# A change to a kernel

A Trainium2 kernel in raw Bass. Each change is traced through the code before it is run; then its result is given, and at the end why.

## The inputs

The reference program's inputs, by name, type and shape:

~~~text
L0_attn_x: float32 [2, 2048, 512]
L0_attn_conv_w: float32 [512, 1, 4]
L0_attn_conv_b: float32 [512]
L0_attn_xproj_w: float32 [160, 512]
L0_attn_dtproj_w: float32 [512, 128]
L0_attn_dtproj_b: float32 [512]
L0_attn_A_log: float32 [512, 16]
L0_attn_D_param: float32 [512]
L0_ffn_wg: float32 [512, 8]
L0_ffn_fc1_w: float32 [8, 512, 2048]
L0_ffn_fc1_b: float32 [8, 2048]
L0_ffn_fc2_w: float32 [8, 2048, 512]
L0_ffn_fc2_b: float32 [8, 512]
~~~

## The kernel

This version passes the check below. Parts that the changes do not touch are left out, as marked.

~~~python
from contextlib import ExitStack
import numpy as np
import concourse.bass as bass
from concourse import mybir
F32 = mybir.dt.float32
F32R = mybir.dt.float32r
I32 = mybir.dt.int32
ALU = mybir.AluOpType
ACT = mybir.ActivationFunctionType
AX = mybir.AxisListType.X
ds = bass.ds
P = 128
B, T, D = 2, 2048, 512
S = B * T
KT = D // P
N = 16
TAPS = 4
R = 128
E, HID = 8, 2048
CAP = 2 * S // E
CH = 512
NCH = S // CH
CPB = T // CH
TPC = CH // P
NT = S // P
TILES = CAP // P
QH = 512
NQ = HID // QH
HT = QH // P
HALO = TAPS - 1
EPS = 1e-5
TRASH = E * CAP
NPQ = N // NQ
TPP = 2
NP = NT // TPP
C_TAP, C_CONVB, C_DTB, C_ALOG = 0, TAPS, TAPS + 1, TAPS + 2
class Scratch:
    def __init__(self, nc):
        def dram(name, shape):
            return nc.dram_tensor(name, shape, F32).ap()
        self.xn = dram("xn_rows", (S, D))
        self.slots = dram("slot_table", (E * CAP + 2 * S, 2))
        self.y = dram("moe_rows", (S + CAP, D))
        self.delta = dram("delta_chunks", (NCH, P, KT, CH))
        self.u = dram("u_chunks", (NCH, P, KT, CH))
        self.b = dram("b_chunks", (NCH, N, CH))
        self.s = dram("s_rows", (S, D))
def memory(nc, ctx):
    def sb(name, shape, dt=F32):
        return ctx.enter_context(nc.sbuf_tensor(name, shape, dt))
    def psum(name, shape):
        return ctx.enter_context(nc.psum_tensor(name, shape, F32))
    def sems(prefix, names):
        return {n: ctx.enter_context(nc.semaphore(prefix + n)) for n in names.split()}
    return sb, psum, sems
def apart(eng, sem):
    eng.sem_inc(sem, 1)
def front(nc, a, dr, keep):
    with ExitStack() as ctx:
        sb, psum, sems = memory(nc, ctx)
        VT = KT - 1
        ident, tri, ones = keep["ident"], sb("f_tri", [P, P]), sb("f_ones", [P, P])
        wg = sb("wg_sb", [P, KT, E])
        xprojT = sb("xprojT_sb", [P, KT, R + 2 * N])
        dtprojT = sb("dtprojT_sb", [P, D])
        chan = sb("chan_sb", [P, KT, C_ALOG + N])
        rev, reset = sb("rev_sb", [P, NT, E]), sb("reset_sb", [P, E, NT])
        tokens = sb("tokens_sb", [P, 3, NT])
        mhalf = sb("mhalf_sb", [P, TPC])
        vacant = sb("vacant_sb", [P, E, TILES, 2])
        filled = sb("filled_sb", [P, E, TILES, 2])
        xin = [keep["got"][:], keep["s_acc"][:], keep["raw"][:].rearrange("p (j d) -> p j d", d=D)]
        RING = len(xin)
        xn = sb("xn_sb", [P, 2, TPC, D])
        stats = sb("stats_sb", [P, 2, TPC, 6])
        moments = sb("moments_sb", [P, 2, TPC, 2])
# ... lines 77 to 86 left out
        back = sb("back_sb", [P, KT, CH])
        u_now = xn
        rt = [sb(f"rt{i}", [P, NT, E]) for i in range(4)]
        mask = [sb(f"mask{s}", [P, NT, E]) for s in range(2)]
# ... lines 91 to 102 left out
        s_ = sems("f_", """early consts x_in0 x_in1 x_in2 xn_out0 xn_out1 cleared stats moments power normed xT xT_copied
            lgT lgT_copied lg lg_copied route shifted exped diag conv_pe masks counted tallied placed defaults scattered table
            indexed halo taps silu proj dtin bc_rows b_out0 b_out1 dt dt_read absz expz
            lnz rounded dropped soft delta u_done delta_out u_out0 u_out1 neg_a ct ct_copied first_rows first_weight
            pe_at act_at dve_at sp_at pool_at""")
        early = ((ident, "ident"), (mhalf, "mhalf"), (wg, "wg"))
        consts = ((chan, "chan"), (tri, "tri"), (ones, "ones"), (rev, "rev"),
                  (reset, "reset"), (tokens, "tokens"), (xprojT, "xprojT"), (dtprojT, "dtprojT"),
                  (vacant, "vacant"), (keep["b1"], "fc1_b"), (keep["going"], "going"))
        HALVES = (slice(0, KT // 2), slice(KT // 2, KT))
        def copied(ch):
            return KT * ch + sum((c + 1) % CPB != 0 for c in range(ch))
        block = ctx.enter_context(nc.Block())
        @block.sync
        def _(sp):
            def load(ch):
                if ch >= RING:
                    sp.wait_ge(s_["normed"], ch - RING + 1)
                sp.dma_start(xin[ch % RING], a["x"][ch]).then_inc(s_[f"x_in{ch % RING}"], 16)
            def store(ch):
                sp.wait_ge(s_["normed"], ch + 1)
                sp.dma_start(dr.xn[ch * CH:(ch + 1) * CH].rearrange("(j p) d -> p j d", p=P), xn[:, ch % 2]).then_inc(s_[f"xn_out{ch % 2}"], 16)
            load(0)
            for dst, src in early:
                sp.dma_start(dst[:], a[src]).then_inc(s_["early"], 16)
            for ch in range(1, RING):
                load(ch)
            for dst, src in consts:
                sp.dma_start(dst[:], a[src]).then_inc(s_["consts"], 16)
            for ch in range(NCH):
                if ch + RING < NCH:
                    load(ch + RING)
                store(ch)
            sp.wait_ge(s_["consts"], 16 * len(consts))
            sp.dma_start(dr.slots[0:TRASH].rearrange("(e p j) k -> p e j k", p=P, j=TILES), vacant[:]).then_inc(s_["defaults"], 16)
            sp.dma_start(keep["raw"][:], a["w1"][0]).then_inc(s_["first_weight"], 16)
            def store_du(ch):
                sp.wait_ge(s_["delta"], 2 * ch + 2)
                apart(sp, s_["sp_at"])
                sp.dma_start(dr.delta[ch], ln[:]).then_inc(s_["delta_out"], 16)
                for n, h in enumerate(HALVES):
                    sp.wait_ge(s_["u_done"], 2 * ch + n + 1)
                    apart(sp, s_["sp_at"])
                    sp.dma_start(dr.u[ch, :, h], u_now[:, ch % 2, h]).then_inc(s_[f"u_out{ch % 2}"], 16)
            for ch in range(NCH):
                store_du(ch)
# ... lines 149 to 155 left out
        def _(pe):
            pe.wait_ge(s_["early"], 16 * len(early))
            def turn(ch):
                pe.wait_ge(s_["normed"], ch + 1)
                if ch > 0:
                    pe.wait_ge(s_["xT_copied"], copied(ch))
                for kt in range(KT):
                    for j in range(TPC):
                        mm = pe.transpose(pT[:, kt, j * P:(j + 1) * P], xn[:, ch % 2, j, kt * P:(kt + 1) * P], ident[:])
                    mm.then_inc(s_["xT"], 1)
            def logits_T(ch):
                pe.wait_ge(s_["xT_copied"], copied(ch) + KT)
                if ch > 0:
                    pe.wait_ge(s_["lgT_copied"], ch)
                for kt in range(KT):
                    mm = pe.matmul(pX[0:E, 0, :], wg[:, kt, :], xnT[:, ch, kt, HALO:], start=(kt == 0), stop=(kt == KT - 1))
                mm.then_inc(s_["lgT"], 1)
            def turn_logits(ch):
                pe.wait_ge(s_["lgT_copied"], ch + 1)
                if ch > 0:
                    pe.wait_ge(s_["lg_copied"], ch)
                for j in range(TPC):
                    mm = pe.transpose(pX[:, 1, j * E:(j + 1) * E], lgT[:, j * P:(j + 1) * P], ident[0:E, 0:E])
                mm.then_inc(s_["lg"], 1)
            def convolve(ch):
                if ch >= 2:
                    pe.wait_ge(s_["silu"], KT * (ch - 1))
                for k in range(TAPS):
                    mm = pe.matmul(pC[:, ch % 2, :], diag[:, k, :], xnT[:, ch, VT, HALO - k:HALO - k + CH],
                                   start=(k == 0), stop=(k == TAPS - 1))
                mm.then_inc(s_["conv_pe"], 1)
            def project(ch):
# ... lines 188 to 193 left out
                for kt in range(KT):
                    pe.wait_ge(s_["silu"], KT * ch + kt + 1)
                    xs = xnT[:, ch, kt, HALO:]
                    pe.matmul(pX[:, 0, :], xprojT[:, kt, 0:R], xs, start=(kt == 0), stop=(kt == KT - 1))
                    mm = pe.matmul(pX[0:2 * N, 1, :], xprojT[:, kt, R:], xs, start=(kt == 0), stop=(kt == KT - 1))
                mm.then_inc(s_["proj"], 1)
            def turn_c(ch):
                pe.wait_ge(s_["bc_rows"], ch + 1)
                apart(pe, s_["pe_at"])
                for tb in range(TPC):
                    mm = pe.transpose(pX[:, 1, tb * 2 * N:(tb + 1) * 2 * N], bcrows[:, ch % 2, tb * P:(tb + 1) * P], ident[0:2 * N, 0:2 * N])
                mm.then_inc(s_["ct"], 1)
            def widen_dt(ch):
                pe.wait_ge(s_["dtin"], ch + 1)
                for kt in range(KT):
                    if ch > 0:
                        pe.wait_ge(s_["dt_read"], KT * (ch - 1) + kt + 1)
                    pe.matmul(pT[:, kt, :], dtprojT[:, kt * P:(kt + 1) * P], dtin[:], start=True, stop=True).then_inc(s_["dt"], 1)
            def count(s):
                pe.wait_ge(s_["masks"], s + 1)
                for k, w in enumerate((tri, ones)):
                    mm = pe.matmul(pT[:, s, k * NT * E:(k + 1) * NT * E], w[:], mask[s][:].rearrange("p t e -> p (t e)"), start=True, stop=True)
                mm.then_inc(s_["counted"], 1)
# ... lines 217 to 241 left out
        def _(act):
            def copy_xT(ch):
                for kt in range(KT):
                    act.wait_ge(s_["xT"], KT * ch + kt + 1)
                    act.activation(xnT[:, ch, kt, HALO:], pT[:, kt, :], ACT.Copy).then_inc(s_["xT_copied"], 1)
                if (ch + 1) % CPB != 0:
                    act.activation(xnT[:, ch + 1, :, 0:HALO], pT[:, :, CH - HALO:], ACT.Copy).then_inc(s_["xT_copied"], 1)
            def copy_lgT(ch):
                act.wait_ge(s_["lgT"], ch + 1)
                if ch > 0:
                    act.wait_ge(s_["lg"], ch)
                act.activation(lgT[:], pX[0:E, 0, :], ACT.Copy).then_inc(s_["lgT_copied"], 1)
            def copy_lg(ch):
                act.wait_ge(s_["lg"], ch + 1)
                act.activation(logits[:, TPC * ch:TPC * (ch + 1), :], pX[:, 1, 0:TPC * E].rearrange("p (j e) -> p j e", e=E), ACT.Copy).then_inc(s_["lg_copied"], 1)
# ... lines 257 to 264 left out
            def warm_silu():
                act.activation(warm[:, 1:2], warm[:, 0:1], ACT.Silu)
            def silu(ch):
                for kt in range(VT):
                    act.wait_ge(s_["taps"], VT * (TAPS * ch + HALO) + kt + 1)
                    apart(act, s_["act_at"])
                    act.activation(xnT[:, ch, kt, HALO:], conv[:, ch % 2, kt, :], ACT.Silu).then_inc(s_["silu"], 1)
                act.wait_ge(s_["conv_pe"], ch + 1)
                apart(act, s_["act_at"])
                act.activation(xnT[:, ch, VT, HALO:], pC[:, ch % 2, :], ACT.Silu, bias=chan[:, VT, C_CONVB:C_CONVB + 1]).then_inc(s_["silu"], 1)
            def copy_projection(ch):
                act.wait_ge(s_["proj"], ch + 1)
                if ch > 0:
                    act.wait_ge(s_["dt"], KT * ch)
                act.activation(dtin[:], pX[:, 0, :], ACT.Copy).then_inc(s_["dtin"], 1)
                if ch >= 2:
                    act.wait_ge(s_[f"b_out{ch % 2}"], 16 * (ch // 2))
                act.activation(bcrows[:, ch % 2, :], pX[0:2 * N, 1, :], ACT.Copy).then_inc(s_["bc_rows"], 1)
            def store_b(ch):
                act.wait_ge(s_["bc_rows"], ch + 1)
                act.dma_start(dr.b[ch], bcrows[0:N, ch % 2, :]).then_inc(s_[f"b_out{ch % 2}"], 16)
            def copy_ct(ch):
                act.wait_ge(s_["ct"], ch + 1)
                apart(act, s_["act_at"])
                act.activation(keep["ct"][:, TPC * ch:TPC * (ch + 1), :], pX[:, 1, 0:TPC * 2 * N].rearrange("p (j n) -> p j n", n=2 * N)[:, :, N:], ACT.Copy).then_inc(s_["ct_copied"], 1)
            def copy_z(ch):
                if ch >= 2:
                    act.wait_ge(s_["soft"], 2 * (ch - 1))
                for kt in range(KT):
                    act.wait_ge(s_["dt"], KT * ch + kt + 1)
                    act.activation(z[:, ch % 2, kt, :], pT[:, kt, :], ACT.Identity, bias=chan[:, kt, C_DTB:C_DTB + 1]).then_inc(s_["dt_read"], 1)
# ... lines 296 to 336 left out
        def _(pool):
            pool.wait_ge(s_["early"], 16 * len(early))
            def power(ch):
                pool.wait_ge(s_["moments"], ch + 1)
                apart(pool, s_["pool_at"])
                pool.tensor_tensor(keep["rstd"][:, ch, :], moments[:, ch % 2, :, 1], mhalf[:], ALU.pow).then_inc(s_["power"], 1)
                pool.tensor_copy(keep["mean"][:, ch, :], moments[:, ch % 2, :, 0]).then_inc(s_["power"], 1)
# ... lines 344 to 356 left out
            pool.wait_ge(s_["scattered"], 16 * 2 * NT)
            pool.dma_start(filled[:], dr.slots[0:TRASH].rearrange("(e p j) k -> p e j k", p=P, j=TILES)).then_inc(s_["table"], 16)
            pool.wait_ge(s_["table"], 16)
            apart(pool, s_["pool_at"])
# ... lines 361 to 374 left out
        def _(dve):
# ... lines 376 to 397 left out
            def norm(ch):
                u, v = ch % RING, ch % 2
                dve.wait_ge(s_["power"], 2 * ch + 1)
                if ch >= 2:
                    dve.wait_ge(s_[f"xn_out{v}"], 16 * (ch // 2))
                    dve.wait_ge(s_["xT"], KT * (ch - 1))
                for j in range(TPC):
                    op = dve.tensor_scalar(xn[:, v, j, :], xin[u][:, j, :], moments[:, v, j, 0:1], keep["rstd"][:, ch, j:j + 1],
                                           ALU.subtract, ALU.mult)
                op.then_inc(s_["normed"], 1)
# ... lines 408 to 415 left out
            def convolve(ch):
                if ch >= 2:
                    dve.wait_ge(s_["silu"], KT * (ch - 2) + VT)
                dve.wait_ge(s_["xT_copied"], copied(ch) + VT)
                for k in range(TAPS):
# ... lines 421 to 434 left out
            def link(op):
                chain[0] += 1
                op.then_inc(s_["route"], 1)
                dve.wait_ge(s_["route"], chain[0])
            def wide(x):
                return x[:].unsqueeze(2).to_broadcast([P, NT, E])
# ... lines 441 to 461 left out
            for s in range(2):
                link(dve.tensor_tensor(entry[:, s, :, 1], best[s][:], c1[:], ALU.mult))
                link(dve.tensor_copy(entry[:, s, :, 0], tokens[:, 0, :]))
            for s in range(2):
# ... lines 466 to 469 left out
                link(dve.tensor_tensor_scan(incl[s][:].rearrange("p e t -> p (e t)"), reset[:].rearrange("p e t -> p (e t)"),
                                            tot[:].rearrange("p e t -> p (e t)"), 0.0, ALU.mult, ALU.add))
                link(dve.tensor_tensor(excl[:], incl[s][:], tot[:], ALU.subtract))
                if s == 1:
                    link(dve.tensor_tensor(excl[:], excl[:], incl[0][:, :, NT - 1:NT].to_broadcast([P, E, NT]), ALU.add))
                link(dve.tensor_tensor(rt[0][:], within[:], excl[:].rearrange("p e t -> p t e"), ALU.add))
                link(dve.tensor_tensor(rt[0][:], rt[0][:], mask[s][:], ALU.mult))
                link(dve.tensor_reduce(c0[:], rt[0][:], AX, ALU.add))
                link(dve.tensor_scalar(c1[:], pick[s][:], -float(CAP), float(E * CAP - 1), ALU.mult, ALU.add))
                link(dve.tensor_tensor(c1[:], c1[:], c0[:], ALU.add))
                link(dve.tensor_scalar(c2[:], c0[:], float(CAP), None, ALU.is_le))
                link(dve.tensor_tensor(c1[:], c1[:], tokens[:, 1 + s, :], ALU.subtract))
                link(dve.tensor_tensor(c1[:], c1[:], c2[:], ALU.mult))
                link(dve.tensor_tensor(c1[:], c1[:], tokens[:, 1 + s, :], ALU.add))
                link(dve.tensor_copy(place[:, s, :], c1[:]))
                dve.sem_inc(s_["placed"], 1)
            dve.wait_ge(s_["neg_a"], 1)
            link(dve.tensor_scalar(keep["neg_a"][:], keep["neg_a"][:], -1.0, None, ALU.mult))
            def soft(ch):
                zc = z[:, ch % 2]
# ... lines 490 to 504 left out
                if ch >= 2:
                    dve.wait_ge(s_[f"u_out{ch % 2}"], 32 * (ch // 2))
                else:
                    dve.wait_ge(s_[f"xn_out{ch}"], 16 * NCH // 2)
                for n, h in enumerate(HALVES):
                    dve.wait_ge(s_["delta"], 2 * ch + n + 1)
                    dve.tensor_tensor(u_now[:, ch % 2, h], ln[:, h], xnT[:, ch, h, HALO:], ALU.mult).then_inc(s_["u_done"], 1)
            convolve(2)
            soft(0)
# ... lines 514 to 517 left out
                soft(ch)
def main_loop(nc, a, dr, keep, out):
    with ExitStack() as ctx:
        sb, psum, sems = memory(nc, ctx)
        with ExitStack() as room:
            late = room.enter_context(nc.sbuf_tensor("late_rows", [P, 12, TPC, D], F32))
        xTh, xTl = sb("xTh", [P, KT, CAP], F32R), sb("xTl", [P, KT, CAP], F32R)
        w1h, w1l = sb("w1h", [P, KT, QH], F32R), sb("w1l", [P, KT, QH], F32R)
        hh, hl = sb("hh", [P, 2, HT, 512], F32R), sb("hl", [P, 2, HT, 512], F32R)
        w2h, w2l = sb("w2h", [P, HT, D], F32R), sb("w2l", [P, HT, D], F32R)
        raw, got, s_acc, ident = keep["raw"], keep["got"], keep["s_acc"], keep["ident"]
        part = sb("part", [P, TILES, D])
        b2 = sb("b2_sb", [P, D])
        row_now = sb("row_now", [P, TILES], I32)
        add_now = sb("add_now", [P, TILES], I32)
        u, delta = sb("u_sb", [P, KT, CH]), sb("delta_sb", [P, KT, CH])
        abuf = sb("a_sb", [P, NPQ, KT, CH])
        ub = sb("ub_sb", [P, 2, 2, CH])
        brow = sb("brow_sb", [P, 2, CH])
        state = sb("state", [P, N * KT])
        warm = sb("warm", [P, 2])
        d_row, zeros = sb("d_row", [P, D]), sb("zeros", [P, D])
        pm = psum("pm", [P, 4, 512])
        pt = psum("pt", [P, 4, 512])
        s_ = sems("m_", """raw_in w_hi w_lo x_got0 x_got1 x_got2 x_got3 x_turned x_hi x_lo l1 gelu h_free l2
            acc_free exp h_turned summed bmul scan b_in0 b_in1 d_in u_in0 u_in1 s_out0 s_out1 s_out2 s_out3
            b2_in staged add_staged added0 added1 cleared biased carried act_at dve_at pool_at sp_at
            d_row zeroed skip_in0 skip_in1 skip_in2 skip_in3 skipped silu gated sum out
            """ + " ".join(f"x_chunk{c} s_chunk{c} y_part{2 * c} y_part{2 * c + 1}" for c in range(NCH)))
        block = ctx.enter_context(nc.Block())
        x_rows = [got[:], raw[:].rearrange("p (j d) -> p j d", d=D)] + [late[:, c] for c in range(6)]
        s_rows = [delta[:], u[:]] + [late[:, c] for c in (6, 8, 7, 9, 10)] + [s_acc[:]]
        y_rows = ([abuf[:, m] for m in range(NPQ)] + [part[:, 0:TPC, :], part[:, TPC:, :]] +
                  [late[:, 11], ub[:].rearrange("p h k d -> p (h k) d")])
        LAST = NQ * NCH
        ROWS = (S + CAP) // 8
        def half(rows, p):
            return rows[p // 2][:, TPP * (p % 2):TPP * (p % 2 + 1), :]
        STEPS = 16
        LAG = 4
        GROUPS = STEPS * NQ
        LATE = 6
        def groups(e, q, s):
            return GROUPS * e + STEPS * q + s - LAG
        def bank(s, last):
            return s % 4 if not last or s < 8 else 2 * (s - 8) % 4
        def chunks(eng, body):
            body(0)
            with eng.Fori(1, NCH - 1) as e:
                body(e)
            body(NCH - 1)
        def begins(e):
            return isinstance(e, int) and e == 0
        def ends(e):
            return isinstance(e, int) and e == NCH - 1
        def quarters(e, eng, quarter):
            quarter(e * NQ, 0, True, False)
            with eng.Fori(1, NQ - 1) as q:
                quarter(e * NQ + q, q, False, False)
            quarter(e * NQ + NQ - 1, NQ - 1, False, not ends(e))
        @block.sync
        def _(sp):
            sp.sem_inc(s_["raw_in"], 16)
            sp.dma_start(d_row[:], a["D"].to_broadcast([P, D])).then_inc(s_["d_row"], 16)
            def load_x(c):
                sp.dma_start(x_rows[c], a["x"][c]).then_inc(s_[f"x_chunk{c}"], 16)
            def chunk(e):
                def load_b(it, q, m):
                    sp.wait_ge(s_["bmul"], 8 * it + 2 * m + 2)
                    src = dr.b[ds(e, 1)].rearrange("o n t -> n (o t)")[ds(NPQ * q + m, 1)]
                    sp.dma_start(brow[:, m % 2], src.to_broadcast([P, CH])).then_inc(s_[f"b_in{m % 2}"], 16)
                def weights(it, which):
                    sp.wait_ge(s_["w_lo"], 2 * it + which + 1)
                    sp.wait_ge(s_["w_hi"], 2 * it + which + 1)
                    src = a["w1" if which == 0 else "w2"][ds(it, 1)].rearrange("o p f -> p (o f)")
                    sp.dma_start(raw[:], src).then_inc(s_["raw_in"], 16)
                def load_u(h):
                    sp.wait_ge(s_["bmul"], 8 * NQ * e + 3 + h)
                    sp.dma_start(u[:, 2 * h:2 * h + 2], dr.u[ds(e, 1), :, 2 * h:2 * h + 2, :].rearrange("o p k t -> p (o k) t")).then_inc(s_[f"u_in{h}"], 16)
                def store_s(tb):
                    sp.wait_ge(s_["summed"], GROUPS * e - LAG + 5 + tb)
                    apart(sp, s_["sp_at"])
                    sp.dma_start(dr.s[ds((e - 1) * CH + tb * P, P)], s_acc[:, tb, :]).then_inc(s_[f"s_out{tb}"], 16)
                def load_skip(tb):
                    if begins(e):
                        sp.wait_ge(s_["x_turned"], TPC + tb + 5)
                    else:
                        sp.wait_ge(s_[f"s_out{tb}"], 16 * e)
                    sp.dma_start(s_acc[:, tb, :], dr.xn[ds(e * CH + tb * P, P)]).then_inc(s_[f"skip_in{tb}"], 16)
                def quarter(it, q, first, last):
                    if not (first and begins(e)):
                        weights(it, 0)
                    if first:
                        sp.wait_ge(s_["exp"], 8 * NQ * e + 1)
                        sp.dma_start(delta[:], dr.delta[ds(e, 1)].rearrange("o p k t -> p (o k) t")).then_inc(s_["d_in"], 16)
                        load_u(0)
                    load_b(it, q, 0)
                    if first:
                        load_u(1)
                        sp.wait_ge(s_["biased"], TILES * e + 1)
                        sp.dma_start(b2[:], a["fc2_b"][ds(e, 1)].to_broadcast([P, D])).then_inc(s_["b2_in"], 16)
                    weights(it, 1)
                    load_b(it, q, 1)
                    if first:
                        for pair in ((0, 1), (2, 3)):
                            if not begins(e):
                                for tb in pair:
                                    store_s(tb)
                            if pair[0] == 0:
                                for tb in pair:
                                    load_skip(tb)
                    for m in range(2, NPQ):
                        load_b(it, q, m)
                        if first and m == 2:
                            for tb in (2, 3):
                                load_skip(tb)
                        if begins(e):
                            sp.wait_ge(s_["cleared"], 3)
                            sp.dma_start(dr.y[ds((2 * q + m - 2) * ROWS, ROWS)].rearrange("(r p) d -> p r d", p=P),
                                         zeros[:].unsqueeze(1).to_broadcast([P, ROWS // P, D])).then_inc(s_["zeroed"], 16)
                    if first and ends(e):
                        sp.wait_ge(s_["x_turned"], TILES * NCH + 4)
                        load_x(0)
                quarters(e, sp, quarter)
            chunks(sp, chunk)
            def load_s(c):
                sp.dma_start(s_rows[c], dr.s[c * CH:(c + 1) * CH].rearrange("(j p) d -> p j d", p=P)).then_inc(s_[f"s_chunk{c}"], 16)
            def load_y(p):
                rows = slice(p * TPP * P, (p + 1) * TPP * P)
                sp.dma_start(half(y_rows, p), dr.y[rows].rearrange("(j p) d -> p j d", p=P)).then_inc(s_[f"y_part{p}"], 16)
            def store(p):
                sp.wait_ge(s_["sum"], p + 1)
                sp.dma_start(out[p].rearrange("(j p) d -> p j d", p=P), half(x_rows, p)).then_inc(s_["out"], 16)
            for tb in range(TPC):
                sp.wait_ge(s_[f"s_out{tb}"], 16 * (NCH - 1))
            sp.wait_ge(s_["exp"], 8 * LAST + 1)
            load_s(0)
            sp.wait_ge(s_["w_lo"], 2 * LAST + 1)
            sp.wait_ge(s_["w_hi"], 2 * LAST + 1)
            load_x(1)
            sp.wait_ge(s_["l1"], 8 * LAST + 1)
            for c in range(2, NCH):
                load_x(c)
            sp.wait_ge(s_["bmul"], 8 * LAST + 4)
            load_s(1)
            sp.wait_ge(s_["l2"], 8 * LAST - 3)
            for c in (2, 3):
                load_s(c)
            sp.wait_ge(s_["l2"], 8 * LAST + 1)
            for c in (4, 5, 6):
                load_s(c)
# ... lines 669 to 678 left out
        def _(pe):
            for name, credits in (("x_turned", 4), ("l1", 1), ("l2", 1)):
                pe.sem_inc(s_[name], credits)
            def three(out, stat, mov, start, stop):
                (sh, sl), (mh, ml) = stat, mov
                pe.matmul(out, sl, mh, start=start, stop=False)
                pe.matmul(out, sh, ml, start=False, stop=False)
                return pe.matmul(out, sh, mh, start=False, stop=stop)
            def turn_x(e, t, out):
                if not begins(e):
                    pe.wait_ge(s_[f"x_got{t % 4}"], 16 * (2 * (e - 1) + t // 4) + 16)
                rows = s_acc if begins(e) and t >= TPC else got
                for kt in range(KT):
                    mm = pe.transpose(out[:, kt * P:(kt + 1) * P], rows[:, t % 4, kt * P:(kt + 1) * P], ident[:])
                mm.then_inc(s_["x_turned"], 1)
            def turn_h(e, q, s, first, last):
                m, tb = (s - LAG) // 4 % NPQ, (s - LAG) % 4
                g = groups(e, q, s)
                if tb == 0:
                    pe.wait_ge(s_["scan"], 8 * (e * NQ + q) + 2 * ((s - LAG) // 4) + 4)
                if first and s < 4:
                    if s % 2 == 0:
                        pe.wait_ge(s_["summed"], groups(e, q, -2 + s // 2) + 5)
                    else:
                        pe.wait_ge(s_["x_lo"], TILES * e + 6 + s // 2 + 3)
                elif last and s >= 8:
                    pe.wait_ge(s_["summed"], groups(e, q, 4 + 2 * (s - 8) if s < 10 else s - 2) + 5)
                else:
                    pe.wait_ge(s_["summed"], g + 1)
                for kt in range(KT):
                    mm = pe.transpose(pt[:, bank(s, last), kt * P:(kt + 1) * P], abuf[:, m, kt, tb * P:(tb + 1) * P], ident[:])
                mm.then_inc(s_["h_turned"], 1)
            for t in range(TILES):
                turn_x(0, t, pm[:, t, :] if t < TPC else pt[:, t - TPC, :])
            def chunk(e):
                def quarter(it, q, first, last):
                    def step(s):
                        if not (first and begins(e) and s < LAG):
                            turn_h(e, q, s, first, last)
                    pe.wait_ge(s_["w_lo"], 2 * it + 2)
                    for s in range(8):
                        g, j = s // 4, s % 4
                        if first and j == 0:
                            pe.wait_ge(s_["x_lo"], TILES * e + 4 * g + 6)
                        if s < 4:
                            pe.wait_ge(s_["acc_free"], 8 * it + s + 5)
                        else:
                            pe.wait_ge(s_["h_free"], 8 * it + s - 3)
                        for kt in range(KT):
                            w = (w1h[:, kt, j * P:(j + 1) * P], w1l[:, kt, j * P:(j + 1) * P])
                            x = (xTh[:, kt, g * 512:(g + 1) * 512], xTl[:, kt, g * 512:(g + 1) * 512])
                            mm = three(pm[:, j, :], w, x, kt == 0, kt == KT - 1)
                        mm.then_inc(s_["l1"], 1)
                        step(s)
                    pe.wait_ge(s_["w_lo"], 2 * it + 3)
                    for t in range(TILES):
                        g, c = t // 4, (t % 4) * P
                        if t < 4:
                            pe.wait_ge(s_["h_free"], 8 * it + 5 + t)
                        else:
                            pe.wait_ge(s_["acc_free"], 8 * it + t - 4 + 9)
                        for j in range(HT):
                            mm = three(pm[:, t % 4, :], (hh[:, g, j, c:c + P], hl[:, g, j, c:c + P]),
                                       (w2h[:, j, :], w2l[:, j, :]), j == 0, j == HT - 1)
                        mm.then_inc(s_["l2"], 1)
                        step(8 + t)
                        if last:
                            if t < 2:
                                pe.wait_ge(s_["summed"], groups(e, q, 5 + 2 * t) + 5)
                            else:
                                pe.wait_ge(s_["x_lo"], TILES * (e + 1) + t - 2 + 3)
                            turn_x(e + 1, t, pt[:, (1 + 2 * t) % 4, :])
# ... lines 751 to 755 left out
        def _(act):
# ... lines 757 to 759 left out
            def split_x(e, t, bank):
                act.wait_ge(s_["x_turned"], TILES * e + t + 5)
                act.activation(xTh[:, :, t * P:(t + 1) * P], bank.rearrange("p (k s) -> p k s", k=KT), ACT.Copy).then_inc(s_["x_hi"], 1)
            def split_w(it, which):
                hi = w1h if which == 0 else w2h
                act.wait_ge(s_["raw_in"], 16 * (2 * it + which) + 16)
                act.wait_ge(s_["l1" if which == 0 else "l2"], 8 * it + 1)
                act.activation(hi[:].rearrange("p k f -> p (k f)"), raw[:], ACT.Copy).then_inc(s_["w_hi"], 1)
            def going(e):
                return keep["going"][:, ds(e, 1)]
            def chunk(e):
                def bias_part(t):
                    if t % 4 == 0:
                        if not begins(e):
                            act.wait_ge(s_[f"added{t // 4}"], 64 * e)
                        act.wait_ge(s_["b2_in"], 16 * e + 16)
                        apart(act, s_["act_at"])
                    gate = keep["gate"][:].rearrange("p e j -> p (e j)")[:, ds(TILES * e + t, 1)]
                    act.activation(part[:, t, :], b2[:], ACT.Copy, scale=gate).then_inc(s_["biased"], 1)
                def quarter(it, q, first, last):
                    def exp(i):
                        m, h = i // 2, i % 2
                        if h == 0 and not (first and begins(e)):
                            act.wait_ge(s_["h_turned"], 16 * it + 4 * m - 12)
                            apart(act, s_["act_at"])
                            ends = abuf[:, m, :, CH - 1:CH]
                            if first:
                                act.activation(state[:, (N - NPQ + m) * KT:(N - NPQ + m + 1) * KT].unsqueeze(2), ends, ACT.Copy,
                                               scale=going(e)).then_inc(s_["carried"], 1)
                            else:
                                act.activation(state[:, ds(q * NPQ * KT + (m - NPQ) * KT, KT)].unsqueeze(2), ends, ACT.Copy,
                                               scale=going(e + 1)).then_inc(s_["carried"], 1)
                            act.wait_ge(s_["h_turned"], 16 * it + 4 * m - 12)
                            act.wait_ge(s_["carried"], 4 * it + m - 3)
                        for k in range(2):
                            kt = 2 * h + k
                            col = (q * NPQ + m) * KT + kt
                            op = act.activation(abuf[:, m, kt, :], delta[:, kt, :], ACT.Exp,
                                                scale=keep["neg_a"][:].rearrange("p n k -> p (n k)")[:, ds(col, 1)])
                        op.then_inc(s_["exp"], 1)
                    if not (first and begins(e)):
                        split_w(it, 0)
                    tokens = first and not begins(e)
                    lag = 2 if tokens else 0
                    for i in range(LATE + lag):
                        if tokens:
                            split_x(e, i, pt[:, (1 + 2 * i) % 4, :])
                        if first and i == lag:
                            act.wait_ge(s_["d_in"], 16 * e + 16)
                        if i >= lag:
                            exp(i - lag)
                    act.activation(warm[:, 1:2], warm[:, 0:1], ACT.Gelu)
                    for g in range(2):
                        for j in range(HT):
                            act.wait_ge(s_["l1"], 8 * it + 4 * g + j + 2)
                            apart(act, s_["act_at"])
                            bias = keep["b1"][:, ds(4 * it + j, 1)]
                            act.activation(hh[:, g, j, :], pm[:, j, :], ACT.Gelu, bias=bias)
                            act.activation(pm[:, j, :], pm[:, j, :], ACT.Gelu, bias=bias).then_inc(s_["gelu"], 1)
                            if g == 0 and j == 1:
                                split_w(it, 1)
                        if g == 0:
                            for i in range(LATE, 8):
                                exp(i)
                    if first:
                        for t in range(TILES):
                            bias_part(t)
                quarters(e, act, quarter)
            split_w(0, 0)
            for t in range(TILES):
                split_x(0, t, pm[:, t, :] if t < TPC else pt[:, t - TPC, :])
            chunks(act, chunk)
            def silu(p):
                act.wait_ge(s_[f"y_part{p}"], 16)
                act.activation(half(y_rows, p), half(y_rows, p), ACT.Silu).then_inc(s_["silu"], 1)
            for p in range(NP):
                silu(p)
        @block.gpsimd
        def _(pool):
            pool.sem_inc(s_["w_lo"], 1)
            pool.sem_inc(s_["bmul"], 4)
            def stage_rows(e):
                pool.wait_ge(s_["x_turned"], TILES * e + 4)
                pool.tensor_copy(row_now[:], keep["row"][:, ds(e, 1), :].rearrange("p o j -> p (o j)")).then_inc(s_["staged"], 1)
            def gather(e, t):
                pool.wait_ge(s_["staged"], e)
                pool.wait_ge(s_["x_turned"], TILES * e + t + 1)
                apart(pool, s_["pool_at"])
                pool.indirect_dma_start(got[:, t % 4, :], None, dr.xn, bass.IndirectOffsetOnAxis(ap=row_now[:, t:t + 1], axis=0)).then_inc(s_[f"x_got{t % 4}"], 16)
            def stage_adds(e):
                pool.wait_ge(s_["acc_free"], 8 * NQ * e + 8)
                pool.tensor_copy(add_now[:], keep["add_row"][:, ds(e, 1), :].rearrange("p o j -> p (o j)")).then_inc(s_["add_staged"], 1)
                pool.wait_ge(s_["zeroed"], 16 * 8)
                pool.wait_ge(s_["add_staged"], e)
                apart(pool, s_["pool_at"])
            def add_tile(t):
                pool.indirect_dma_start(dr.y, bass.IndirectOffsetOnAxis(ap=add_now[:, t:t + 1], axis=0), part[:, t, :], None,
                                        compute_op=ALU.add).then_inc(s_[f"added{t // 4}"], 16)
            LOWS = {0: (0, 1), 2: (1, 0), 3: (1, 1)}
            ADDS = {1: (0, 1), 2: (2, 3), 3: (4,), 4: (5, 6), 5: (7,)}
            GATHERS = {1: (0, 1), 2: (2,), 3: (3,), 5: (4, 5), 6: (6,), 7: (7,)}
            def chunk(e):
                def quarter(it, q, first, last):
                    def low(which, part):
                        hi, lo = ((w1h, w1l), (w2h, w2l))[which]
                        pool.wait_ge(s_["w_hi"], 2 * it + which + 2)
                        w = raw[:].rearrange("p (k f) -> p k f", k=KT)
                        k = slice(KT // 2 * part, KT // 2 * (part + 1))
                        op = pool.tensor_tensor(lo[:, k], w[:, k], hi[:, k].bitcast(F32), ALU.subtract)
                        if part == 1:
                            op.then_inc(s_["w_lo"], 1)
                    low(0, 0)
                    if first and begins(e):
                        low(0, 1)
                    for i in range(8):
                        m, h = i // 2, i % 2
                        if first and i < 2:
                            pool.wait_ge(s_[f"u_in{i}"], 16 * e + 16)
                        if h == 0:
                            pool.wait_ge(s_[f"b_in{m % 2}"], 16 * (2 * it + m // 2) + 16)
                        pool.wait_ge(s_["scan"], 8 * it + i + 1)
                        pool.tensor_tensor(ub[:, h], u[:, 2 * h:2 * h + 2, :], brow[:, m % 2:m % 2 + 1, :].to_broadcast([P, 2, CH]), ALU.mult).then_inc(s_["bmul"], 1)
                        if i in LOWS and not (first and begins(e) and i == 0):
                            low(*LOWS[i])
                        if first and not begins(e):
                            if i == 1:
                                stage_adds(e)
                            for t in ADDS.get(i, ()):
                                add_tile(t)
                        if last:
                            if i == 0:
                                stage_rows(e + 1)
                            for t in GATHERS.get(i, ()):
                                gather(e + 1, t)
                quarters(e, pool, quarter)
            chunks(pool, chunk)
            pool.tensor_copy(add_now[:], keep["add_row"][:, NCH, :]).then_inc(s_["add_staged"], 1)
            pool.wait_ge(s_["add_staged"], NCH)
            for t in range(TILES):
                pool.wait_ge(s_["acc_free"], 8 * NQ * NCH + t + 1)
                add_tile(t)
        @block.vector
        def _(dve):
            dve.memset(warm[:], 0.0).then_inc(s_["cleared"], 1)
            dve.memset(state[:], 0.0).then_inc(s_["cleared"], 1)
            dve.memset(zeros[:], 0.0).then_inc(s_["cleared"], 1)
            dve.wait_ge(s_["cleared"], 3)
            for name, credits in (("x_lo", 2), ("acc_free", 8), ("scan", 2), ("summed", 4), ("biased", 1)):
                dve.sem_inc(s_[name], credits)
            def low_x(e, t, bank):
                dve.wait_ge(s_["x_hi"], TILES * e + t + 1)
                dve.tensor_tensor(xTl[:, :, t * P:(t + 1) * P], bank.rearrange("p (k s) -> p k s", k=KT),
                                  xTh[:, :, t * P:(t + 1) * P].bitcast(F32), ALU.subtract).then_inc(s_["x_lo"], 1)
            def sum_up(e, q, s, first, last):
                n, tb, g = (s - LAG) // 4, (s - LAG) % 4, groups(e, q, s)
                dve.wait_ge(s_["h_turned"], g + 1)
                dve.wait_ge(s_["summed"], g + 1)
                starts = first and n == 0
                behind = first and n < 0
                c = keep["ct"][:].rearrange("p t n -> p (t n)")
                if behind:
                    c = c[:, ds((TPC * (e - 1) + tb) * N + N + n, 1)]
                else:
                    c = c[:, ds((TPC * e + tb) * N + q * NPQ + n, 1)]
                h, acc = pt[:, bank(s, last), :], s_acc[:, tb, :]
                if starts:
                    dve.wait_ge(s_["skipped"], TPC * e + tb + 1)
                dve.scalar_tensor_tensor(out=acc, in0=h, scalar=c, in1=acc, op0=ALU.mult, op1=ALU.add).then_inc(s_["summed"], 1)
            def skip(e, tb):
                dve.wait_ge(s_[f"skip_in{tb}"], 16 * e + 16)
                dve.tensor_tensor(s_acc[:, tb, :], s_acc[:, tb, :], d_row[:], ALU.mult).then_inc(s_["skipped"], 1)
            for t in range(TILES):
                low_x(0, t, pm[:, t, :] if t < TPC else pt[:, t - TPC, :])
            dve.wait_ge(s_["d_row"], 16)
            def chunk(e):
                def low_h(it, s):
                    g, j = s // 4, s % 4
                    dve.wait_ge(s_["gelu"], 8 * it + s + 1)
                    dve.tensor_tensor(hl[:, g, j, :], pm[:, j, :], hh[:, g, j, :].bitcast(F32), ALU.subtract).then_inc(s_["h_free"], 1)
                def add_part(it, t, first):
                    gate = keep["gate"][:].rearrange("p e j -> p (e j)")[:, ds(8 * e + t, 1)]
                    if first:
                        dve.wait_ge(s_["biased"], TILES * e + t + 2)
                    dve.wait_ge(s_["l2"], 8 * it + t + 2)
                    dve.scalar_tensor_tensor(out=part[:, t, :], in0=pm[:, t % 4, :], scalar=gate, in1=part[:, t, :],
                                             op0=ALU.mult, op1=ALU.add).then_inc(s_["acc_free"], 1)
                def quarter(it, q, first, last):
                    def scans(i):
                        m, h = i // 2, i % 2
                        dve.wait_ge(s_["exp"], 8 * it + i + 2)
                        dve.wait_ge(s_["bmul"], 8 * it + i + 5)
                        for k in range(2):
                            col = (q * NPQ + m) * KT + 2 * h + k
                            op = dve.tensor_tensor_scan(abuf[:, m, 2 * h + k, :], abuf[:, m, 2 * h + k, :], ub[:, h, k, :],
                                                        state[:, ds(col, 1)], ALU.mult, ALU.add)
                        op.then_inc(s_["scan"], 1)
                    for s in range(STEPS):
                        if s % 2 == 0:
                            scans(s // 2)
                        if s >= 8:
                            add_part(it, s - 8, first)
                        if not (first and begins(e) and s < LAG):
                            sum_up(e, q, s, first, last)
                        if first and LAG <= s + 1 < LAG + TPC:
                            skip(e, s + 1 - LAG)
                        if s < 8:
                            low_h(it, s)
                        elif last:
                            low_x(e + 1, s - 8, pt[:, (1 + 2 * (s - 8)) % 4, :])
                quarters(e, dve, quarter)
            chunks(dve, chunk)
            for s in range(LAG):
                sum_up(NCH, 0, s, True, False)
            def gate(p):
                if p < NP - 2:
                    dve.wait_ge(s_[f"s_chunk{p // 2}"], 16)
                dve.wait_ge(s_["silu"], p + 1)
                dve.tensor_tensor(half(s_rows, p), half(s_rows, p), half(y_rows, p), ALU.mult).then_inc(s_["gated"], 1)
            def add_x(p):
                dve.wait_ge(s_["gated"], p + 1)
                dve.tensor_tensor(half(x_rows, p), half(x_rows, p), half(s_rows, p), ALU.add).then_inc(s_["sum"], 1)
            dve.wait_ge(s_["summed"], GROUPS * NCH + 4)
            gate(0)
            for p in range(NP):
                if p + 1 < NP:
                    gate(p + 1)
                add_x(p)
def build(nc, a, out):
    dr = Scratch(nc)
    with ExitStack() as ctx:
        sb, _, _ = memory(nc, ctx)
        keep = {
# ... lines 992 to 1000 left out
            "got": sb("got_keep", [P, TPC, D]),
            "s_acc": sb("s_acc_keep", [P, TPC, D]),
            "ident": sb("ident_keep", [P, P]),
            "raw": sb("raw_keep", [P, KT * QH]),
        }
        front(nc, a, dr, keep)
        main_loop(nc, a, dr, keep, out)
def lay_out(i):
    def per_channel(x):
        return x.reshape(KT, P, -1).transpose(1, 0, 2)
    chan = np.concatenate([per_channel(x) for x in (
        i["L0_attn_conv_w"].reshape(D, TAPS), i["L0_attn_conv_b"], i["L0_attn_dtproj_b"], i["L0_attn_A_log"])], axis=2)
    w1 = i["L0_ffn_fc1_w"].reshape(E, KT, P, NQ, QH).transpose(0, 3, 2, 1, 4)
    w2 = i["L0_ffn_fc2_w"].reshape(E, NQ, HT, P, D).transpose(0, 1, 3, 2, 4)
    return {
        "x": i["L0_attn_x"].reshape(NCH, TPC, P, D).transpose(0, 2, 1, 3),
        "chan": chan,
# ... lines 1018 to 1020 left out
        "wg": i["L0_ffn_wg"].reshape(KT, P, E).transpose(1, 0, 2),
        "w1": w1.reshape(E * NQ, P, KT * QH),
        "w2": w2.reshape(E * NQ, P, HT * D),
        "fc1_b": i["L0_ffn_fc1_b"].reshape(E * HID // P, P).T,
        "fc2_b": i["L0_ffn_fc2_b"],
    }
def constants():
# ... lines 1028 to 1033 left out
    reset[:, :, 0] = 0
    return {
        "ident": np.eye(P, dtype=f),
        "tri": np.triu(np.ones((P, P), f)),
# ... lines 1038 to 1045 left out
def kernel(**inputs):
# ... lines 1047 to 1052 left out
    for name, value in given.items():
        value = np.ascontiguousarray(value)
        arrays[f"in_{name}"] = value
        aps[name] = nc.dram_tensor(f"in_{name}", value.shape, mybir.dt.from_np(value.dtype), kind="ExternalInput").ap()
    out = nc.dram_tensor("out", (NT // 2, 2 * P, D), F32, kind="ExternalOutput").ap()
# ... lines 1058 to 1061 left out
~~~

## The check

Each version is built for the chip and then run in the instruction-level simulator with its race detector on. The run must end, and the outputs must be finite and agree with the reference within bounds. A version can fail by a data race, a semaphore race, a deadlock, NaN or inf, wrong values, a read of memory that it has not written, or a refusal by the build. The simulator fills memory that was never written with NaN and refuses most reads of bytes that still belong to an earlier tile.

## Change 1, to the kernel above

~~~diff
--- before.py
+++ after.py
@@ -45,6 +45,7 @@
         self.u = dram("u_chunks", (NCH, P, KT, CH))
         self.b = dram("b_chunks", (NCH, N, CH))
         self.s = dram("s_rows", (S, D))
+        self.skip = dram("skip_rows", (S, D))
 def memory(nc, ctx):
     def sb(name, shape, dt=F32):
         return ctx.enter_context(nc.sbuf_tensor(name, shape, dt))
@@ -542,7 +543,7 @@
         s_ = sems("m_", """raw_in w_hi w_lo x_got0 x_got1 x_got2 x_got3 x_turned x_hi x_lo l1 gelu h_free l2
             acc_free exp h_turned summed bmul scan b_in0 b_in1 d_in u_in0 u_in1 s_out0 s_out1 s_out2 s_out3
             b2_in staged add_staged added0 added1 cleared biased carried act_at dve_at pool_at sp_at
-            d_row zeroed skip_in0 skip_in1 skip_in2 skip_in3 skipped silu gated sum out
+            d_row zeroed skip_in0 skip_in1 skip_in2 skip_in3 skipped ahead_in ahead ahead_out0 ahead_out1 ahead_out2 ahead_out3 silu gated sum out
             """ + " ".join(f"x_chunk{c} s_chunk{c} y_part{2 * c} y_part{2 * c + 1}" for c in range(NCH)))
         block = ctx.enter_context(nc.Block())
         x_rows = [got[:], raw[:].rearrange("p (j d) -> p j d", d=D)] + [late[:, c] for c in range(6)]
@@ -603,7 +604,24 @@
                         sp.wait_ge(s_["x_turned"], TPC + tb + 5)
                     else:
                         sp.wait_ge(s_[f"s_out{tb}"], 16 * e)
-                    sp.dma_start(s_acc[:, tb, :], dr.xn[ds(e * CH + tb * P, P)]).then_inc(s_[f"skip_in{tb}"], 16)
+                        sp.wait_ge(s_[f"ahead_out{tb}"], 16 * e)
+                    src = dr.xn if begins(e) else dr.skip
+                    sp.dma_start(s_acc[:, tb, :], src[ds(e * CH + tb * P, P)]).then_inc(s_[f"skip_in{tb}"], 16)
+                def before(q, k):
+                    return TPC * e + 2 * (q - 1) + k
+                def fetch_ahead(q, k):
+                    if k == 0:
+                        sp.wait_ge(s_["biased"], TILES * (e + 1) + 1)
+                    tb = 2 * (q - 1) + k
+                    if tb > 0:
+                        sp.wait_ge(s_[f"ahead_out{tb - 1}"], 16 * e + 16)
+                    elif not begins(e):
+                        sp.wait_ge(s_["ahead_out3"], 16 * e)
+                    apart(sp, s_["sp_at"])
+                    sp.dma_start(b2[:], dr.xn[ds((e + 1) * CH + (2 * (q - 1) + k) * P, P)]).then_inc(s_["ahead_in"], 16)
+                def store_ahead(q, k):
+                    sp.wait_ge(s_["ahead"], before(q, k) + 1)
+                    sp.dma_start(dr.skip[ds((e + 1) * CH + (2 * (q - 1) + k) * P, P)], b2[:]).then_inc(s_[f"ahead_out{2 * (q - 1) + k}"], 16)
                 def quarter(it, q, first, last):
                     if not (first and begins(e)):
                         weights(it, 0)
@@ -612,6 +630,9 @@
                         sp.dma_start(delta[:], dr.delta[ds(e, 1)].rearrange("o p k t -> p (o k) t")).then_inc(s_["d_in"], 16)
                         load_u(0)
                     load_b(it, q, 0)
+                    ahead = 1 <= q < NQ - 1 and not ends(e)
+                    if ahead:
+                        fetch_ahead(q, 0)
                     if first:
                         load_u(1)
                         sp.wait_ge(s_["biased"], TILES * e + 1)
@@ -628,6 +649,11 @@
                                     load_skip(tb)
                     for m in range(2, NPQ):
                         load_b(it, q, m)
+                        if ahead and m == 2:
+                            store_ahead(q, 0)
+                        if ahead and m == 3:
+                            fetch_ahead(q, 1)
+                            store_ahead(q, 1)
                         if first and m == 2:
                             for tb in (2, 3):
                                 load_skip(tb)
@@ -638,7 +664,8 @@
                     if first and ends(e):
                         sp.wait_ge(s_["x_turned"], TILES * NCH + 4)
                         load_x(0)
-                quarters(e, sp, quarter)
+                for q in range(NQ):
+                    quarter(e * NQ + q, q, q == 0, q == NQ - 1 and not ends(e))
             chunks(sp, chunk)
             def load_s(c):
                 sp.dma_start(s_rows[c], dr.s[c * CH:(c + 1) * CH].rearrange("(j p) d -> p j d", p=P)).then_inc(s_[f"s_chunk{c}"], 16)
@@ -879,6 +906,13 @@
                             pool.wait_ge(s_[f"b_in{m % 2}"], 16 * (2 * it + m // 2) + 16)
                         pool.wait_ge(s_["scan"], 8 * it + i + 1)
                         pool.tensor_tensor(ub[:, h], u[:, 2 * h:2 * h + 2, :], brow[:, m % 2:m % 2 + 1, :].to_broadcast([P, 2, CH]), ALU.mult).then_inc(s_["bmul"], 1)
+                        if 1 <= q < NQ - 1 and not ends(e) and i in (4, 7):
+                            k = 0 if i == 4 else 1
+                            if i == 4:
+                                pool.wait_ge(s_["d_row"], 16)
+                            pool.wait_ge(s_["ahead_in"], 16 * (TPC * e + 2 * (q - 1) + k) + 16)
+                            apart(pool, s_["pool_at"])
+                            pool.tensor_tensor(b2[:], b2[:], d_row[:], ALU.mult).then_inc(s_["ahead"], 1)
                         if i in LOWS and not (first and begins(e) and i == 0):
                             low(*LOWS[i])
                         if first and not begins(e):
@@ -891,7 +925,8 @@
                                 stage_rows(e + 1)
                             for t in GATHERS.get(i, ()):
                                 gather(e + 1, t)
-                quarters(e, pool, quarter)
+                for q in range(NQ):
+                    quarter(e * NQ + q, q, q == 0, q == NQ - 1 and not ends(e))
             chunks(pool, chunk)
             pool.tensor_copy(add_now[:], keep["add_row"][:, NCH, :]).then_inc(s_["add_staged"], 1)
             pool.wait_ge(s_["add_staged"], NCH)
@@ -923,7 +958,10 @@
                     c = c[:, ds((TPC * e + tb) * N + q * NPQ + n, 1)]
                 h, acc = pt[:, bank(s, last), :], s_acc[:, tb, :]
                 if starts:
-                    dve.wait_ge(s_["skipped"], TPC * e + tb + 1)
+                    if begins(e):
+                        dve.wait_ge(s_["skipped"], tb + 1)
+                    else:
+                        dve.wait_ge(s_[f"skip_in{tb}"], 16 * e + 16)
                 dve.scalar_tensor_tensor(out=acc, in0=h, scalar=c, in1=acc, op0=ALU.mult, op1=ALU.add).then_inc(s_["summed"], 1)
             def skip(e, tb):
                 dve.wait_ge(s_[f"skip_in{tb}"], 16 * e + 16)
@@ -960,7 +998,7 @@
                             add_part(it, s - 8, first)
                         if not (first and begins(e) and s < LAG):
                             sum_up(e, q, s, first, last)
-                        if first and LAG <= s + 1 < LAG + TPC:
+                        if first and begins(e) and LAG <= s + 1 < LAG + TPC:
                             skip(e, s + 1 - LAG)
                         if s < 8:
                             low_h(it, s)
~~~

### Trace

Step 1, the hunks in order.
- `Scratch` gains `self.skip`, DRAM (S, D).
- The `m_` semaphores gain `ahead_in`, `ahead`, `ahead_out0` to `ahead_out3`.
- `load_skip` reads `dr.skip` for e > 0 and also waits on `ahead_out{tb}`. `before`, `fetch_ahead` and `store_ahead` use `b2` as staging: `dr.xn` to `b2`, then `b2` to `dr.skip`.
- SP's quarter calls `fetch_ahead(q, 0)` after `load_b(it, q, 0)`. It calls `store_ahead(q, 0)` after `load_b` m = 2, and `fetch_ahead(q, 1)` with `store_ahead(q, 1)` after m = 3.
- SP's and Pool's `quarters` become Python loops over q.
- Pool multiplies `b2` by `d_row` in place at i = 4 and i = 7.
- DVE's `sum_up` waits on `skip_in{tb}` for e > 0, and `skip` runs only for chunk 0.

Step 2, constants and legality. NQ = 2048/512 = 4, so `1 <= q < NQ - 1` gives q = 1, 2, and `2*(q-1)+k` gives tb = 0 to 3. The names `ahead_out{...}` use an integer q because SP and Pool are unrolled. The flags `first` and `last` match `quarters`: q == 0, and q == 3 unless `ends(e)`. `b2` and `d_row` are both [128, 512] F32 in SBUF, so a Pool `tensor_tensor` touches no PSUM. The main loop goes from about 84 to 90 semaphores, under the 256 on the core, of which some are reserved. No SBUF is added.

Step 3, who writes `dr.skip` before `load_skip` reads it? Chunk e = 0 writes rows (0+1)*512 + tb*128. Chunk 1 reads 512 + tb*128 after `wait_ge(ahead_out{tb}, 16)`. A middle chunk 3 reads rows 1536 onward, written in chunk 2, after value 48. Chunk 7 reads rows written in chunk 6 after 112, and chunk 7 itself fetches nothing. Bytes and counts agree. `begins(e)` selects `dr.xn` for chunk 0, where DVE still runs `skip`.

Step 4, does DVE read `s_acc` too early? For e > 0, tb, it waits `skip_in{tb}` at 16e + 16, which is load number e + 1. Only the product xn*D arrives there, so dropping the multiply preserves the value. The old contents are protected: `load_skip` waits `s_out{tb}` at 16e, and `store_s` waits on `summed`. Later sums on the same tb follow through the `summed` chain. This closes.

Step 5, can SP and Pool lock each other? Take chunk 0, q = 1, it = 1.
- `fetch_ahead(1, 0)` waits `biased` >= 9. With 1 credit, that is all eight bias parts of chunk 0, which ACT issues at the end of quarter 0, needing nothing from quarter 1.
- `load_b` m = 2 waits `bmul` >= 8 + 6 = 14. With 4 credits that is 10 real products, i = 0 and 1 of this quarter.
- `store_ahead(1, 0)` waits `ahead` >= 1. Pool reaches i = 4 after `b_in0` for m = 2, whose load is already issued, and `ahead_in` >= 16, also issued.
- `load_b` m = 3 then waits for i = 3, already done. Pool's i = 6 needs it and it is issued.
- `fetch_ahead(1, 1)` waits `ahead_out0` >= 16, whose store is issued. `store_ahead(1, 1)` waits `ahead` >= 2, given at Pool's i = 7, which needs real scan 8it + 6, meaning i = 5. That scan depends on exps and products of the same quarter.
- `weights(it+1, 0)` is held behind this, but only quarter it+1 uses it.
No cycle is visible. At q = 2 the ordinals are 3 and 4 for `ahead`, matching `before(2, k) + 1`.

Step 6, are the semaphore increments ordered? Each fetch on `ahead_in` follows a wait on the previous store: tb > 0 waits `ahead_out{tb-1}` at 16e + 16, and tb = 0 of e > 0 waits `ahead_out3` at 16e. That store itself followed Pool's wait on the preceding `ahead_in`. So only one increment of 16 is in flight. `ahead` has one producer. `ahead_out{tb}` grows once per chunk, and the next store on it comes after its wait. This closes too.

Step 7, `b2` within one chunk. ACT reads it in `bias_part`, and the first fetch waits for all eight reads. Pool waits `ahead_in`, the store waits `ahead`, and the next fetch waits the store's `ahead_out`. The chain for tb = 0, 1, 2, 3 is complete. `d_row` is written once and Pool waits `d_row` >= 16.

Step 8, `b2` across the chunk boundary. The last access in chunk 0 is `store_ahead(2, 1)`: `sp.dma_start(dr.skip[...], b2[:]).then_inc(s_["ahead_out3"], 16)`, a DMA that reads `b2`. The next writer is chunk 1, quarter 0: `sp.wait_ge(s_["biased"], TILES * e + 1)` then `sp.dma_start(b2[:], a["fc2_b"]...)`. Does any wait between them cover the store's completion? `biased` >= 9 was met before the first fetch of chunk 0 and says nothing about the store. SP's waits in between are on `w_lo`, `w_hi`, `bmul`, `exp` and, in chunk 0, `cleared`. None of their producers waits on `ahead_out3`.
The waits on `ahead_out3` are in `load_skip(3)`, issued after the b2 load, and in `fetch_ahead(1, 0)` of chunk 1, a quarter later still. Both come too late. The same gap recurs at every boundary through chunk 6 to chunk 7.

Step 9, does sharing SP's queue order the pair? The Trainium skill's DMA page says nothing orders DMAs across the 16 engines, and names the completion semaphore as the ordering an author has. It does grant that, on one engine's queue, an earlier descriptor has finished reading once a later one completes. That is not a promise that the later write starts after the earlier read. Hence the write of `fc2_b` into `b2` and the store's read of `b2` are unordered accesses to the same SBUF bytes. In practice most of two quarters separate them, so the values would probably be right; the fault is in the ordering.

Step 10, remaining places. Lines 669 to 678 and 751 to 759 are left out and nothing is assumed of them. `late_rows` takes 96 KiB, and xTh through w2l take 16+16+8+8+16+16+8+8 = 96 KiB, so `b2` lies past the overlay. The gathers and `fetch_ahead` only read `dr.xn` together.

Step 11, weighing. Counts, data and progress hold. The one fault is the b2 reload in chunk 1 lacking a wait on `ahead_out3`, present on every schedule. The race detector is expected to report it; the residual doubt is whether it credits same-queue order for a read followed by a write.

Verdict before the run: it fails with a data race (chance of passing: 17 in 100).

### Result

The version passed the check. It also gave the right result on a Trainium2 chip.

## Why change 1 passed

A near version failed with a data race:

~~~text
RaceCondition: Single-core race (core 0)
WRITE(b2_sb) without proper synchronization with prior op READ(b2_sb) which is Activation instruction #258, but this WRITE is only synchronized with Activation instructions through #246. The current op is SDMA packets on HWDGE queue of SP (qSPDynamicHW) engines 0,1,2,3,4,5,6,7,8,9,10,11,12,13,14,15 (#74 on engine 0).
Prior Instruction I-6066 : ACT Activation out=[dt.float32@part_set+3584:[[4096, 128], [1, 512]]] in=[dt.float32@b2_sb_set:[[512, 128], [1, 512]], 0, dt.float32@gate_keep_set+7:[[64, 128], [1, 1]], 0] func=ActivationFunctionType.Copy  update:S[m_biased]++1
[cut]
~~~

From that version to this one (the hunks that bear on the fault; 3 others are left out):

~~~diff
--- before.py
+++ after.py
@@ -611,12 +612,15 @@
                 def fetch_ahead(q, k):
                     if k == 0:
-                        pass
-                    if k > 0 or not begins(e):
-                        sp.wait_ge(s_["ahead_out"], 16 * before(q, k))
-                        apart(sp, s_["sp_at"])
+                        sp.wait_ge(s_["biased"], TILES * (e + 1) + 1)
+                    tb = 2 * (q - 1) + k
+                    if tb > 0:
+                        sp.wait_ge(s_[f"ahead_out{tb - 1}"], 16 * e + 16)
+                    elif not begins(e):
+                        sp.wait_ge(s_["ahead_out3"], 16 * e)
+                    apart(sp, s_["sp_at"])
                     sp.dma_start(b2[:], dr.xn[ds((e + 1) * CH + (2 * (q - 1) + k) * P, P)]).then_inc(s_["ahead_in"], 16)
                 def store_ahead(q, k):
-                    pass
-                    sp.dma_start(dr.skip[ds((e + 1) * CH + (2 * (q - 1) + k) * P, P)], b2[:]).then_inc(s_["ahead_out"], 16)
+                    sp.wait_ge(s_["ahead"], before(q, k) + 1)
+                    sp.dma_start(dr.skip[ds((e + 1) * CH + (2 * (q - 1) + k) * P, P)], b2[:]).then_inc(s_[f"ahead_out{2 * (q - 1) + k}"], 16)
                 def quarter(it, q, first, last):
                     if not (first and begins(e)):
~~~

The easiest place to break is `b2`, shared by ACT's bias reads and the new staging. The near version replaced `sp.wait_ge(s_["biased"], TILES * (e + 1) + 1)` with `pass`. Its message names a WRITE(b2_sb) against an ACT read with `part_set+3584` and `gate_keep_set+7`: 3584 = 7*512, so `bias_part(7)` of chunk 0. The writer, likely `fetch_ahead(1, 0)`, was synchronized only through ACT #246, not #258. In the passing version the wait is for 9, one credit plus eight reads, so it covers that last read.

Inside a chunk, `ahead_in`, `ahead` and `ahead_out{tb}` chain fetch, product and store.

At the chunk boundary no wait names `ahead_out3` before the `fc2_b` load, yet order exists. In chunk e+1, `load_b(it, 0, 0)` waits `bmul` >= 8it+2. Less four credits, that is i = 5 of the previous quarter 3, which follows Pool's wait on `b_in0` for m = 2. That load was issued on SP's queue after the last `store_ahead`. Both have 128 outer rows, so 16 engines each by the Trainium skill's DMA page. The page also says a later completion on an engine's queue means the earlier descriptor finished reading. The b2 load is issued after that wait. That the checker credits this is inferred from the pass.

The trace in hindsight. Steps 8 and 9 went wrong. Step 8 asked only whether a producer waits on `ahead_out3`, and listed `bmul` as irrelevant. Step 9 cited the rule about finished reads, then applied it to the bare pair: "not a promise that the later write starts after the earlier read". It did not look for an intermediate DMA, issued after the store, whose completion SP had already waited for.

The printed code has one: `pool.wait_ge(s_[f"b_in{m % 2}"], 16 * (2 * it + m // 2) + 16)`, then the `bmul` increment, then `sp.wait_ge(s_["bmul"], 8 * it + 2 * m + 2)` ahead of the `fc2_b` load. Recounting with the four credits shows that the quarter 3 load of m = 2 had landed.

Step 11's "present on every schedule" falls with it. Step 9's "most of two quarters" is also too long: the last store follows Pool's i = 7 of quarter 2, and the `fc2_b` load follows the end of quarter 3's products, so about one quarter separates them. Step 5 read the `biased` count of 9 correctly but only as a progress question; step 7 did use it for the ACT reads. The other counts, 14, 84 to 90 and both 96 KiB sums, hold on recount.

To carry over. When a buffer read by a DMA store is overwritten later, look for a DMA issued after the store on the same queue and the same engines whose full completion the writer's issuer has already waited for, through other engines and net of credits. That finishes the earlier read.
